# A change to a kernel

A Trainium2 kernel in raw Bass. Each change is traced through the code before it is run; then its result is given, and at the end why.

## The inputs

The reference program's inputs, by name, type and shape:

~~~text
L0_attn_x: float32 [16, 512, 128]
L0_attn_W_kv: float32 [128, 32]
L0_attn_g_kv: float32 [32]
L0_attn_W_kdec: float32 [32, 128]
L0_attn_W_vdec: float32 [32, 128]
L0_attn_W_q: float32 [128, 64]
L0_attn_W_qdec: float32 [64, 128]
L0_attn_W_krope: float32 [128, 512]
L0_attn_W_qrope: float32 [64, 512]
L0_attn_W_o: float32 [128, 128]
L0_ffn_router_w: float32 [16, 128]
L0_ffn_correction_bias: float32 [16]
L0_ffn_gate_w: float32 [16, 128, 32]
L0_ffn_up_w: float32 [16, 128, 32]
L0_ffn_down_w: float32 [16, 32, 128]
L0_ffn_shared_gate_w: float32 [256, 128]
L0_ffn_shared_up_w: float32 [256, 128]
L0_ffn_shared_down_w: float32 [128, 256]
~~~

## The kernel

This version passes the check below. Parts that the changes do not touch are left out, as marked.

~~~python
import concourse.bass as bass
from concourse import mybir
from contextlib import ExitStack
B, T, C = 16, 512, 128
NH, HD, RD = 16, 8, 32
FD = HD + RD
QR, KR = 64, 32
E, NG, HE = 16, 4, 32
EG = E // NG
TOPG, TOPK = 2, 4
HS = 256
P = 128
NT = T // P
RMS_EPS, LN_EPS = 1e-6, 1e-5
BH = P // FD
FR = BH * FD
SLOTS = (2 * NH + BH - 1) // BH * BH
FB = SLOTS // BH
HG = 4
GROUPS = NH // HG
PAIRS = NH // 2
SCALE = 1.0 / float(FD) ** 0.5
HIDDEN = -1e30
SLOT = 32
VW = HD + 1
PS = 5
MAX_STEPS = (((0, 3, 0),), ((0, 2, 0), (0, 0, 384)), ((1, 3, 0),), ((1, 2, 0), (1, 0, 384)),
             ((0, 1, 0), (1, 1, 256)))
EXP_STEPS = (((0, 0, 0),), ((0, 1, 0), (0, 3, 384)), ((1, 0, 0),), ((1, 1, 0), (1, 3, 384)),
             ((0, 2, 0), (1, 2, 256)))
SB = PS * PAIRS
HALVES = 2
CHUNKS = 6
AHEAD = 13
def steady_steps():
    at = [[] for _ in range(SB)]
    def put(step, *item):
        at[step].append(item)
# ... lines 39 to 71 left out
STEADY = steady_steps()
ITEMS = {phase: [item for item in STEADY if item[1] in batches] for phase, batches in
         (("before", (1,)), ("first", (0, 1)), ("steady", (-1, 0, 1)), ("last", (-1, 0)), ("after", (-1,)))}
SCRATCH = ("turn_x", "latents", "k_rope", "q_rope", "contents", "features", "turn_heads",
           "project_out", "turn_x1", "logits")
SCRATCH_BANKS = (2, 3)
def scratch_uses(b, phase):
    def uses(p):
        return [item for item in ITEMS[p] if item[0] in SCRATCH]
    n0, n1, n2, n3 = (len(uses(p)) // 2 for p in ("before", "first", "steady", "last"))
    start = {"before": 0, "first": n0, "steady": n2 * (b - 1) + (n0 + n1), "last": n0 + n1 + n2 * (B - 2),
             "after": n0 + n1 + n2 * (B - 2) + n3}[phase]
    return {item: (n % 2, start + (n // 2 + 1)) for n, item in enumerate(uses(phase))}
def slots_of(n, i, half):
    heads = [h for h in range(NH * half // HALVES, NH * (half + 1) // HALVES) if (n * NH + h) % BH == i]
    return heads[0], heads[-1] + 1, (n * NH + heads[0]) // BH, (n * NH + heads[-1]) // BH + 1
STACKED = 16 * CHUNKS * BH
def after(engine, semaphore, value):
    if not isinstance(value, int) or value > 0:
        engine.wait_ge(semaphore, value)
def mla_moe_kernel(nc, x, w_qkv, w_kvdec, g_kv, w_qdec, w_krope, w_qrope, w_o, router, bias,
                   gate, up, down, sgate, sup, sdown, cos, sin, out, x1_dram, x1t_dram, cw_dram):
    f32, f32r, bf16 = mybir.dt.float32, mybir.dt.float32r, mybir.dt.bfloat16
    ALU, ACT, AX = mybir.AluOpType, mybir.ActivationFunctionType, mybir.AxisListType
    ctx = ExitStack()
    def sb(name, shape, dt=f32):
        return ctx.enter_context(nc.sbuf_tensor(name, shape, dt))
    def sem(name):
        return ctx.enter_context(nc.semaphore(name))
    with ctx:
# ... lines 102 to 113 left out
        ident = sb("ident", [P, P])
# ... lines 115 to 117 left out
        mhalf = sb("mhalf", [P, NT])
        tick = sb("tick", [P, 2])
# ... lines 120 to 126 left out
        feat = sb("feat", [P, 2, SLOTS, FD])
        turned = [sb("tk", [P, NH, RD]), sb("tq", [P, NH, RD])]
        hi = sb("hi", [P, FB, T], f32r)
        lo = sb("lo", [P, FB, T], f32r)
# ... lines 131 to 140 left out
        st6 = sb("st6", [P, NT, 6])
        mv = sb("mv", [P, NT, 2])
        ve = sb("ve", [P, NT])
        rstd = sb("rstd", [P, NT])
# ... lines 145 to 159 left out
        psum = ctx.enter_context(nc.psum_tensor("psum", [P, 8, T], f32))
# ... lines 161 to 163 left out
        CONSTS = 9
# ... lines 165 to 193 left out
        s_cw = sem("expert_weights_ready")
# ... lines 195 to 198 left out
        FE = E * HE
        FH = FE + HS
        HB = FH // P
        arena = probs[:, :, :, :].rearrange("p a s t -> p (a s t)")
        taken = [0]
        def view(size):
            taken[0] += size
            return arena[:, taken[0] - size:taken[0]]
        wge, wue, wsh, wdn = view(FE), view(FE), view(2 * HS), view(FH)
        xd = [view(NT * C).rearrange("p (n d) -> p n d", n=NT) for _ in range(2)]
        xdt = [view(T) for _ in range(2)]
        cwd = [view(NT * E).rearrange("p (n e) -> p n e", n=NT) for _ in range(2)]
        act_out = [view(FH) for _ in range(2)]
        hid = [view(FH) for _ in range(2)]
        hidt = [view(FH).rearrange("p (k t) -> p k t", k=HB) for _ in range(2)]
        zd = [view(NT * C).rearrange("p (n d) -> p n d", n=NT) for _ in range(2)]
        yd = [v[:, :, :] for v in (xn, x1)]
        s_we = sem("expert_matrices_loaded")
        s_dx = [sem(f"chunk_loaded{q}") for q in range(2)]
        s_g = sem("gates_made")
        s_u = sem("hidden_made")
        s_act = sem("gates_activated")
        s_hid = sem("hidden_multiplied")
        s_hw = sem("hidden_weighted")
        s_ht = sem("hidden_transposed")
        s_hta = sem("hidden_copied_by_scalar")
        s_htv = sem("hidden_copied_by_vector")
        s_yd = sem("down_projected")
        s_zd = sem("residual_added")
        s_vd = sem("chunk_variance_ready")
        s_rd = sem("chunk_rstd_ready")
        s_od = sem("chunk_normalised")
        s_out = [sem(f"chunk_stored{q}") for q in range(2)]
        s_dvd = sem("dve_chain_of_experts")
        block = ctx.enter_context(nc.Block())
        @block.sync
        def _(sp):
            for dst, src in ((wqkv[:, :], w_qkv), (wkvd[QR:QR + KR, 0:2 * P], w_kvdec), (gkv[QR:QR + KR, :], g_kv),
# ... lines 237 to 240 left out
                             (sin_sb[:, :, :], sin.rearrange("(n p) d -> p n d", p=P))):
                sp.dma_start(dst, src).then_inc(s_w, 16)
            def attend(b, phase):
                use = scratch_uses(b, phase)
                for item in ITEMS[phase]:
                    kind, d, u, k = item
                    c = b + d
                    if kind == "load_x":
                        after(sp, s_qct, c)
                        sp.dma_start(xn[:, :, :], x[c].rearrange("(n p) d -> p n d", p=P)).then_inc(s_x, 16)
                    elif kind == "load_residual":
                        after(sp, s_x1, NT * c)
                        sp.dma_start(xr[:, :, :], x[c].rearrange("(n p) d -> p n d", p=P)).then_inc(s_xr, 16)
                    elif kind == "stack":
                        if k == 0:
                            if u == 0:
                                n, made = use[("features", 1, NT - 1, 2)]
                                after(sp, s_read[n], made)
                            after(sp, s_exp, SB * c - (SB // 2 if u == 0 else 0))
                        n, part = k // 3, k % 3
                        stack, source = ((ks, (hi, lo, hi)), (qs, (hi, hi, lo)))[n]
                        for i in range(BH):
                            h0, h1, f0, f1 = slots_of(n, i, u)
                            sp.dma_start(stack[part * FD:part * FD + FD, h0:h1:BH, :].bitcast(f32),
                                         source[part][i * FD:i * FD + FD, f0:f1, :].bitcast(f32)).then_inc(s_stk[u], 16)
                    elif kind == "rows":
                        after(sp, s_mh, GROUPS * c + u + 1)
                        after(sp, s_ml, GROUPS * c + u + 1)
                        for n in range(2):
                            sp.dma_start(qs[3 * FD + n:3 * FD + n + 1, HG * u:HG * u + HG, :].bitcast(f32),
                                         rows[:, 0, n, :].bitcast(f32)).then_inc(s_row[u], 16)
                    elif kind == "turn_x1":
                        after(sp, s_x1, NT * c + NT)
                        sp.dma_start(x1_dram[c].rearrange("(n p) d -> p n d", p=P), x1[:, :, :]).then_inc(s_kept, 16)
                    elif kind == "logits":
                        n, made = use[("turn_x1", -1, 0, 0)]
                        after(sp, s_read[n], made)
                        sp.dma_start(x1t_dram[c], x1t[:, :]).then_inc(s_keptt, 16)
                    elif kind == "route" and u == 6:
                        after(sp, s_cw, c + 1)
                        sp.dma_start(cw_dram[c], cw[:, :, :].rearrange("p n e -> p (n e)")).then_inc(s_keptw, 16)
            attend(-1, "before")
            attend(0, "first")
# ... lines 284 to 291 left out
            for dst, src in ((wge, gate), (wue, up), (wsh[:, 0:HS], sgate), (wsh[:, HS:], sup),
                             (wdn[:, 0:FE].rearrange("p (k c) -> p k c", c=C), down.rearrange("(k p) c -> p k c", p=P)),
                             (wdn[:, FE:].rearrange("p (k c) -> p k c", c=C), sdown.rearrange("(k p) c -> p k c", p=P))):
                sp.dma_start(dst, src).then_inc(s_we, 16)
            with sp.Fori(0, B // 2) as i:
                for q in range(2):
                    b = 2 * i + q
                    sp.wait_ge(s_u, NT * 2 * i)
                    sp.wait_ge(s_zd, NT * 2 * i)
                    sp.dma_start(xd[q], x1_dram[b].rearrange("(n p) d -> p n d", p=P)).then_inc(s_dx[q], 16)
                    sp.dma_start(xdt[q], x1t_dram[b]).then_inc(s_dx[q], 16)
                    sp.dma_start(cwd[q].rearrange("p n e -> p (n e)"), cw_dram[b]).then_inc(s_dx[q], 16)
                for q in range(2):
                    b = 2 * i + q
                    sp.wait_ge(s_od, NT * b + NT)
                    sp.dma_start(out[b].rearrange("(n p) d -> p n d", p=P), yd[q]).then_inc(s_out[q], 16)
            for q in range(2):
                sp.wait_ge(s_out[q], 16 * (B // 2))
        @block.gpsimd
        def _(pool):
            pool.memset(ident[:, :], 0.0).then_inc(s_zero, 1)
            pool.memset(identb[:, :], 0.0).then_inc(s_zero, 1)
            pool.memset(maskb[:, :], 0.0).then_inc(s_zero, 1)
            pool.memset(lower[:, :, :], 0.0).then_inc(s_zero, 1)
            pool.memset(feat[:, :, 2 * NH:, :], 0.0).then_inc(s_zero, 1)
            pool.memset(ones[:, :], 1.0).then_inc(s_const, 1)
            pool.memset(mhalf[:, :], -0.5).then_inc(s_const, 1)
            pool.wait_ge(s_zero, 5)
            for m in (ident, identb):
                pool.affine_select(out=m[:, :], in_=m[:, :], compare_op=ALU.not_equal, fill=1.0, base=0,
                                   pattern=[[-1, P]], channel_multiplier=1).then_inc(s_const, 1)
            pool.affine_select(out=maskb[:, :], in_=maskb[:, :], compare_op=ALU.is_ge, fill=HIDDEN, base=0,
                               pattern=[[-1, P]], channel_multiplier=1).then_inc(s_const, 1)
            pool.affine_select(out=lower[:, :, :], in_=lower[:, :, :], compare_op=ALU.is_ge, fill=1.0, base=0,
                               pattern=[[-1, E], [1, E]], channel_multiplier=0).then_inc(s_const, 1)
            def attend(b, phase):
                use = scratch_uses(b, phase)
                for item in ITEMS[phase]:
                    kind, d, u, k = item
                    c = b + d
                    if kind == "contents":
                        if u == 0:
                            after(pool, s_va, c)
                        after(pool, s_ms, NT * c + u + 1)
                        pool.tensor_tensor(out=rr[:, u:u + 1], in0=ms[:, u:u + 1], in1=mhalf[:, 0:1],
                                           op=ALU.pow).then_inc(s_rr, 1)
                    elif kind in ("k_rope", "q_rope"):
                        n = kind == "q_rope"
                        bank, made = use[item]
                        after(pool, s_read[bank], made)
                        rope = feat[:, u % 2, NH * n:NH * n + NH, HD:]
                        pool.tensor_tensor(out=rope, in0=rope, in1=turned[n][:, :, :], op=ALU.add).then_inc(s_rope, 1)
                    elif kind == "values":
                        after(pool, s_pv, GROUPS * c)
                        after(pool, s_vn, NT * c + NT)
                        pool.tensor_tensor(out=va[:, :, 0:NH * VW].rearrange("p n (h d) -> p n h d", h=NH)[:, :, :, 0:HD],
                                           in0=vn[:, :, :, :], in1=rr[:, :].unsqueeze(2).unsqueeze(3).to_broadcast([P, NT, NH, HD]),
                                           op=ALU.mult).then_inc(s_va, 1)
                    elif kind == "exp" and k == PS - 1:
                        after(pool, s_msk, 3 * (PAIRS * c + u))
                        after(pool, s_exp, PS * (PAIRS * c + u) + PS)
                        pool.tensor_tensor(out=tick[:, 1:2], in0=mhalf[:, 0:1], in1=mhalf[:, 0:1], op=ALU.add)
                        at = probs[:, (u // 2) % 2, :, :]
                        s = PS * (u % 2)
                        for part in (at[:, s:s + 4, 0:P], at[:, s + 1:s + 4:2, 3 * P:4 * P],
                                     at[:, s + 4, :].rearrange("p (a c) -> p a c", a=2)[:, :, 0:P]):
                            pool.affine_select(out=part, in_=part, compare_op=ALU.is_ge, fill=0.0, base=0,
                                               pattern=[[0, part.shape[1]], [1, P]],
                                               channel_multiplier=-1).then_inc(s_msk, 1)
                    elif kind == "x1":
                        after(pool, s_var, c + 1)
                        pool.tensor_tensor(out=rstd[:, :], in0=ve[:, :], in1=mhalf[:, :], op=ALU.pow).then_inc(s_rstd, 1)
            attend(-1, "before")
            attend(0, "first")
# ... lines 366 to 369 left out
            with pool.Fori(0, B // 2) as i:
                for q in range(2):
                    pool.wait_ge(s_dx[q], 48 * i + 48)
                    for t in range(NT):
                        n = NT * (2 * i + q) + t
                        pool.wait_ge(s_hid, 2 * n + 2)
                        h = hid[t % 2][:, 0:FE].rearrange("p (e k) -> p e k", e=E)
                        pool.tensor_tensor(out=h, in0=h, in1=cwd[q][:, t, :].unsqueeze(2).to_broadcast([P, E, HE]),
                                           op=ALU.mult).then_inc(s_hw, 1)
                    pool.wait_ge(s_vd, 2 * i + q + 1)
                    pool.tensor_tensor(out=rstd[:, :], in0=ve[:, :], in1=mhalf[:, :], op=ALU.pow).then_inc(s_rd, 1)
        @block.scalar
        def _(act):
            act.wait_ge(s_const, CONSTS)
            def attend(b, phase):
                use = scratch_uses(b, phase)
                for item in ITEMS[phase]:
                    kind, d, u, k = item
                    c = b + d
                    if item in use:
                        n, made = use[item]
                        bank = psum[:, SCRATCH_BANKS[n], :]
                    if kind == "turn_x":
                        after(act, s_made[n], made)
                        act.activation(xt[:, :], bank, ACT.Copy).then_inc(s_read[n], 1)
                    elif kind == "latents":
                        after(act, s_made[n], made)
                        act.activation(qct[:, :], bank[0:QR + KR, :], ACT.Copy).then_inc(s_qct, 1)
                        act.activation(sq[:, :], bank[0:QR + KR, :], ACT.Square).then_inc(s_read[n], 1)
                    elif kind == "contents":
                        after(act, s_va, c)
                        after(act, s_rr, NT * c + u + 1)
                        parts = bank[:, 0:3 * P].rearrange("p (n h d) -> p n h d", n=3, h=NH)
                        act.activation(vn[:, u, :, :], parts[:, 2, :, :], ACT.Copy).then_inc(s_vn, 1)
                        act.activation(feat[:, u % 2, NH:2 * NH, 0:HD], parts[:, 0, :, :], ACT.Copy)
                        act.activation(feat[:, u % 2, 0:NH, 0:HD], parts[:, 1, :, :], ACT.Copy,
                                       scale=rr[:, u:u + 1]).then_inc(s_read[n], 1)
                    elif kind == "features":
                        if u == 0 and k == 0:
                            for half in range(HALVES):
                                after(act, s_stk[half], STACKED * c)
                        after(act, s_made[n], made)
                        f0, f1 = 4 * k, min(4 * k + 4, FB)
                        act.activation(hi[0:FR, f0:f1, u * P:u * P + P],
                                       bank[0:FR, 0:(f1 - f0) * P].rearrange("p (f t) -> p f t", t=P),
                                       ACT.Copy).then_inc(s_hi, 1)
                    elif kind == "exp":
                        m = PS * u + k
                        if m % (2 * PS) == 0:
                            after(act, s_pv, GROUPS * c + u // 2 - 1)
                        after(act, s_st, SB * c + m + 1)
                        act.activation(probs[:, (u // 2) % 2, PS * (u % 2) + k, :], psum[:, 4 + m % 2, :], ACT.Exp,
                                       scale=SCALE).then_inc(s_exp, 1)
                    elif kind == "rows":
                        after(act, s_row[(u - 1) % GROUPS], 32 * c + 32 if u else 32 * c)
                        after(act, s_nmt, GROUPS * c + u + 1)
                        act.activation(rows[:, 0, 0, :], psum[0:HG, 7, :], ACT.Copy).then_inc(s_mh, 1)
                    elif kind == "pv":
                        after(act, s_otr, GROUPS * c + u)
                        after(act, s_pv, GROUPS * c + u + 1)
                        act.activation(ot[:, :], psum[:, 6, :], ACT.Copy).then_inc(s_oc, 1)
                    elif kind == "turn_heads":
                        after(act, s_keptt, 16 * c)
                        after(act, s_made[n], made)
                        act.activation(ont[:, :], bank, ACT.Copy).then_inc(s_read[n], 1)
                    elif kind == "turn_x1":
                        after(act, s_made[n], made)
                        act.activation(x1t[:, :], bank, ACT.Copy).then_inc(s_read[n], 1)
                    elif kind == "logits":
                        after(act, s_cw, c)
                        after(act, s_made[n], made)
                        act.activation(sc[:, :, :], bank[:, 0:NT * E].rearrange("p (n e) -> p n e", n=NT), ACT.Exp,
                                       scale=-1.0).then_inc(s_read[n], 1)
# ... lines 443 to 448 left out
            def copy_hidden(n, t):
                act.wait_ge(s_ht, n + 1)
                act.activation(hidt[t % 2][:, 0:4, :], psum[:, 6, :].rearrange("p (k t) -> p k t", k=4),
                               ACT.Copy).then_inc(s_hta, 1)
            with act.Fori(0, B // 2) as i:
                for m in range(2 * NT):
                    n = 2 * NT * i + m
                    p = m % 2
                    act.wait_ge(s_g, n + 1)
                    act.wait_ge(s_hid, 2 * (n - 1) if m >= 2 else 2 * NT * 2 * i)
                    act.activation(act_out[p][:, 0:FE], psum[:, 3 * p, :], ACT.Silu).then_inc(s_act, 1)
                    if m:
                        copy_hidden(n - 1, m - 1)
                    act.wait_ge(s_u, n + 1)
                    act.activation(act_out[p][:, FE:FH], psum[:, 3 * p + 2, 0:HS], ACT.Silu).then_inc(s_act, 1)
                copy_hidden(2 * NT * i + 2 * NT - 1, 2 * NT - 1)
        @block.vector
        def _(dve):
# ... lines 467 to 469 left out
            dve.tensor_scalar(wkvg[QR:QR + KR, :], wkvd[QR:QR + KR, 0:2 * P], gkv[QR:QR + KR, 0:1], None,
                              ALU.mult).then_inc(s_const, 1)
            LINKS = 37
            def attend(b, phase):
                use = scratch_uses(b, phase)
                linked = [0]
                def link(ins):
                    linked[0] += 1
                    ins.then_inc(s_dve, 1)
                    after(dve, s_dve, LINKS * (b - 1) + linked[0])
                def ranks(out_, mine, other, gt, eq, low):
                    dve.tensor_tensor(gt, other, mine, ALU.is_gt)
                    link(dve.tensor_tensor(eq, other, mine, ALU.is_equal))
                    link(dve.tensor_tensor(eq, eq, low, ALU.mult))
                    link(dve.tensor_tensor(gt, gt, eq, ALU.add))
                    link(dve.tensor_reduce(out_, gt, AX.X, ALU.add))
                for item in ITEMS[phase]:
# ... lines 487 to 491 left out
                    if kind in ("k_rope", "q_rope"):
# ... lines 493 to 496 left out
                        H = RD // 2
# ... lines 498 to 594 left out
                    elif kind == "route":
# ... lines 596 to 601 left out
                        dve.tensor_tensor(cw[:, :, :], rank[:, :, :], wsum[:, 1, :].unsqueeze(2).to_broadcast([P, NT, E]),
                                          ALU.mult).then_inc(s_cw, 1)
                assert linked[0] in (0, LINKS)
            attend(-1, "before")
# ... lines 606 to 610 left out
            DLINKS = 4
            with dve.Fori(0, B // 2) as i:
                linkd = [0]
                def linkx(ins):
                    linkd[0] += 1
                    ins.then_inc(s_dvd, 1)
                    dve.wait_ge(s_dvd, DLINKS * i + linkd[0])
                def down_out(m):
                    n, q, t = 2 * NT * i + m, m // NT, m % NT
                    dve.wait_ge(s_ht, n + 1)
                    dve.tensor_copy(hidt[m % 2][:, 4:HB, :],
                                    psum[:, 7, 0:HS].rearrange("p (k t) -> p k t", k=HB - 4)).then_inc(s_htv, 1)
                    dve.wait_ge(s_yd, n + 1)
                    dve.tensor_tensor(zd[q][:, t, :], psum[:, 7, HS:HS + C], xd[q][:, t, :], ALU.add).then_inc(s_zd, 1)
                def norm(q):
                    b = 2 * i + q
                    dve.wait_ge(s_zd, NT * b + NT)
                    for t in range(NT):
                        a = dve.bn_stats(st6[:, t, :], zd[q][:, t, :])
                    linkx(a)
                    dve.tensor_copy(tick[:, 0:1], mhalf[:, 0:1])
                    for t in range(NT):
                        a = dve.bn_aggr(mv[:, t, :], st6[:, t, :])
                    linkx(a)
                    dve.tensor_scalar(ve[:, :].unsqueeze(2), mv[:, :, 1:2], LN_EPS, None, ALU.add).then_inc(s_vd, 1)
                    dve.wait_ge(s_rd, b + 1)
                    dve.wait_ge(s_out[q], 16 * i)
                    for t in range(NT):
                        dve.tensor_scalar(yd[q][:, t, :], zd[q][:, t, :], mv[:, t, 0:1], rstd[:, t:t + 1],
                                          ALU.subtract, ALU.mult).then_inc(s_od, 1)
                for m in range(2 * NT):
                    n, p = 2 * NT * i + m, m % 2
                    if m % NT == 0:
                        dve.wait_ge(s_dx[m // NT], 48 * i + 48)
                    if m:
                        down_out(m - 1)
                    dve.wait_ge(s_ht, n - 1 if m >= 2 else 2 * NT * i)
                    for c in range(2):
                        dve.wait_ge(s_act, 2 * n + c + 1)
                        dve.wait_ge(s_u, n + 1)
                        a, b_, src = ((0, FE, psum[:, 3 * p + 1, :]), (FE, FH, psum[:, 3 * p + 2, HS:]))[c]
                        dve.tensor_tensor(hid[p][:, a:b_], src, act_out[p][:, a:b_], ALU.mult).then_inc(s_hid, 1)
                    if m == NT:
                        norm(0)
                down_out(2 * NT - 1)
                norm(1)
                assert linkd[0] == DLINKS
        @block.tensor
        def _(pe):
            pe.wait_ge(s_w, 16 * 11)
            pe.wait_ge(s_const, CONSTS)
            def attend(b, phase):
                use = scratch_uses(b, phase)
                def wait_use(item):
                    after(pe, s_read[use[item][0]], use[item][1])
                for item in ITEMS[phase]:
# ... lines 667 to 781 left out
            pe.wait_ge(s_we, 16 * 6)
            pe.wait_ge(s_mxr, SB * B)
            pe.wait_ge(s_exp, SB * B)
            pe.wait_ge(s_on, GROUPS * B)
            pe.wait_ge(s_cw, B)
            def gates(i, m):
                q, t, p = m // NT, m % NT, m % 2
                if t == 0:
                    pe.wait_ge(s_dx[q], 48 * i + 48)
                pe.wait_ge(s_hid, 2 * (2 * NT * i + m - 1) if m >= 2 else 2 * 2 * NT * i)
                pe.matmul(psum[:, 3 * p, :], xdt[q][:, t * P:t * P + P], wge, start=True, stop=True).then_inc(s_g, 1)
            def ups(m):
                q, t, p = m // NT, m % NT, m % 2
                pe.matmul(psum[:, 3 * p + 1, :], xdt[q][:, t * P:t * P + P], wue, start=True, stop=True)
                pe.matmul(psum[:, 3 * p + 2, :], xdt[q][:, t * P:t * P + P], wsh, start=True, stop=True).then_inc(s_u, 1)
            with pe.Fori(0, B // 2) as i:
                gates(i, 0)
                ups(0)
                for m in range(2 * NT):
                    n, p = 2 * NT * i + m, m % 2
                    pe.wait_ge(s_hw, n + 1)
                    pe.wait_ge(s_hta, n)
                    pe.wait_ge(s_zd, n)
                    for k in range(HB):
                        a = pe.transpose(psum[:, 6 + k // 4, (k % 4) * P:(k % 4) * P + P],
                                         hid[p][:, k * P:k * P + P], ident[:, :])
                    a.then_inc(s_ht, 1)
                    if m + 1 < 2 * NT:
                        gates(i, m + 1)
                    pe.wait_ge(s_hta, n + 1)
                    pe.wait_ge(s_htv, n + 1)
                    for k in range(HB):
                        a = pe.matmul(psum[:, 7, HS:HS + C], hidt[p][:, k, :], wdn[:, k * C:k * C + C],
                                      start=k == 0, stop=k == HB - 1)
                    a.then_inc(s_yd, 1)
                    if m + 1 < 2 * NT:
                        ups(m + 1)
def kernel(**inputs):
    import numpy as _np
    import concourse.bacc as _bacc
    from concourse import mybir as _mybir
    from concourse.bass_utils import run_bass_kernel_spmd as _run
    f = {k.split("_", 2)[2]: _np.asarray(v) for k, v in inputs.items() if k.startswith("L0_ffn")}
    a = {k.split("_", 2)[2]: _np.asarray(v) for k, v in inputs.items() if k.startswith("L0_attn")}
    inv_freq = 1.0 / 10000.0 ** (_np.arange(0, RD, 2, dtype=_np.float32) / RD)
    freqs = _np.outer(_np.arange(T, dtype=_np.float32), inv_freq)
    emb = _np.concatenate([freqs, freqs], -1)
    sign = _np.where(_np.arange(RD) < RD // 2, -1.0, 1.0)
    arrays = {
        "x": a["x"],
        "w_qkv": _np.concatenate([a["W_q"], a["W_kv"]], 1),
        "w_kvdec": _np.concatenate([a["W_kdec"], a["W_vdec"]], 1),
        "g_kv": a["g_kv"].reshape(KR, 1),
        "w_qdec": a["W_qdec"],
        "w_krope": a["W_krope"],
        "w_qrope": a["W_qrope"],
        "w_o": a["W_o"],
        "router": f["router_w"].T,
        "bias": f["correction_bias"],
        "gate": f["gate_w"].transpose(1, 0, 2).reshape(C, E * HE),
        "up": f["up_w"].transpose(1, 0, 2).reshape(C, E * HE),
        "down": f["down_w"].reshape(E * HE, C),
        "sgate": f["shared_gate_w"].T,
        "sup": f["shared_up_w"].T,
        "sdown": f["shared_down_w"].T,
        "cos": _np.cos(emb).astype(_np.float32),
        "sin": (_np.sin(emb) * sign).astype(_np.float32),
    }
    nc = _bacc.Bacc("TRN2", target_bir_lowering=False, num_devices=1)
    f32 = _mybir.dt.float32
    sent, args = {}, []
    for name, v in arrays.items():
        sent["in_" + name] = _np.ascontiguousarray(v)
        args.append(nc.dram_tensor("in_" + name, v.shape, f32, kind="ExternalInput").ap())
    args.append(nc.dram_tensor("out_0", (B, T, C), f32, kind="ExternalOutput").ap())
    args.append(nc.dram_tensor("x1_kept", (B, T, C), f32, kind="Internal").ap())
    args.append(nc.dram_tensor("x1t_kept", (B, C, T), f32, kind="Internal").ap())
    args.append(nc.dram_tensor("weights_kept", (B, P, NT * E), f32, kind="Internal").ap())
    mla_moe_kernel(nc, *args)
    r = _run(nc, [sent], core_ids=[0])
    return r.results[0]["out_0"]
~~~

## The check

Each version is built for the chip and then run in the instruction-level simulator with its race detector on. The run must end, and the outputs must be finite and agree with the reference within bounds. A version can fail by a data race, a semaphore race, a deadlock, NaN or inf, wrong values, a read of memory that it has not written, or a refusal by the build. The simulator fills memory that was never written with NaN and refuses most reads of bytes that still belong to an earlier tile. The race detector takes semaphore waits and drains, with what follows from them, as order. Queue order serves between TensorE's matmuls and transposes, except in the row-tile case below; on another engine it does not order a compute instruction's write after an earlier compute instruction's read, whatever the distance. It also counts as data races, when nothing orders them, two engines on one PSUM bank and 32-partition quadrant, reads included; two matmuls from different row tiles of one tiling mode into one bank and quadrant; and two Pool instructions in which different Q7 cores both read or both write the same 16 partitions, the cores being counted from each operand's start partition. A wait on an engine's compute instruction covers its earlier compute instructions. Most reads of SBUF or PSUM bytes last written under another tensor's name are refused, padding included.

## Change 1, to the kernel above

~~~diff
--- before.py
+++ after.py
@@ -86,6 +86,23 @@
     heads = [h for h in range(NH * half // HALVES, NH * (half + 1) // HALVES) if (n * NH + h) % BH == i]
     return heads[0], heads[-1] + 1, (n * NH + heads[0]) // BH, (n * NH + heads[-1]) // BH + 1
 STACKED = 16 * CHUNKS * BH
+FE = E * HE
+FH = FE + HS
+HB = FH // P
+ROUTED = FE // P
+def chunk_items():
+    items = []
+    for n, block in enumerate([*range(ROUTED, HB), *range(ROUTED)]):
+        items.append(("hidden", n, block))
+        if n >= HB - NT:
+            items.append(("down", n - (HB - NT), 0))
+        if n == 3:
+            items.append(("split", 0, 0))
+    items += [("weights", 0, 0), ("norm", 0, 0)]
+    return items
+CHUNK_ITEMS = chunk_items()
+def count_of(c):
+    return c // 2 + 1
 def after(engine, semaphore, value):
     if not isinstance(value, int) or value > 0:
         engine.wait_ge(semaphore, value)
@@ -196,34 +213,44 @@
         s_keptt = sem("x1t_stored")
         s_keptw = sem("expert_weights_stored")
         s_dve = sem("dve_chain")
-        FE = E * HE
-        FH = FE + HS
-        HB = FH // P
         arena = probs[:, :, :, :].rearrange("p a s t -> p (a s t)")
         taken = [0]
         def view(size):
             taken[0] += size
             return arena[:, taken[0] - size:taken[0]]
-        wge, wue, wsh, wdn = view(FE), view(FE), view(2 * HS), view(FH)
+        w_in, wdn = view(3 * T).rearrange("p (n d) -> p n d", n=3), view(FH)
         xd = [view(NT * C).rearrange("p (n d) -> p n d", n=NT) for _ in range(2)]
         xdt = [view(T) for _ in range(2)]
         cwd = [view(NT * E).rearrange("p (n e) -> p n e", n=NT) for _ in range(2)]
-        act_out = [view(FH) for _ in range(2)]
-        hid = [view(FH) for _ in range(2)]
-        hidt = [view(FH).rearrange("p (k t) -> p k t", k=HB) for _ in range(2)]
-        zd = [view(NT * C).rearrange("p (n d) -> p n d", n=NT) for _ in range(2)]
+        act_out = [view(T) for _ in range(2)]
+        spare = feat[:, :, :, :].rearrange("p a s d -> p (a s d)")
+        hid = [view(T) for _ in range(9)] + [spare[:, n * T:n * T + T] for n in range(3)]
+        hid = [hid[0:HB], hid[HB:2 * HB]]
+        picks = spare[0:E, 3 * T:4 * T]
+        zd = [v[:, :, :].rearrange("p h d -> p (h d)").rearrange("p (n d) -> p n d", n=NT) for v in turned]
         yd = [v[:, :, :] for v in (xn, x1)]
+        w_hi, w_lo = hi[:, 0:3, :], lo[:, 0:3, :]
+        x_hi, x_lo = ([v[:, 3 + q, :] for q in range(2)] for v in (hi, lo))
+        cw_hi, cw_lo = ([v[0:E, 5 + q, :] for q in range(2)] for v in (hi, lo))
+        picks_r = hi[0:E, 7, :]
         s_we = sem("expert_matrices_loaded")
-        s_dx = [sem(f"chunk_loaded{q}") for q in range(2)]
+        s_pick = sem("picks_made")
+        s_wh = sem("expert_matrices_high")
+        s_wl = sem("expert_matrices_low")
+        s_dxt = [sem(f"chunk_x1t_loaded{q}") for q in range(2)]
+        s_dx = [sem(f"chunk_x1_loaded{q}") for q in range(2)]
+        s_xh = sem("chunk_high_ready")
+        s_xl = sem("chunk_low_ready")
+        s_ct = sem("chunk_weights_transposed")
+        s_ch = sem("chunk_weights_high")
+        s_cl = sem("chunk_weights_low")
         s_g = sem("gates_made")
-        s_u = sem("hidden_made")
+        s_u = sem("ups_made")
+        s_cb = sem("weights_spread")
         s_act = sem("gates_activated")
-        s_hid = sem("hidden_multiplied")
-        s_hw = sem("hidden_weighted")
-        s_ht = sem("hidden_transposed")
-        s_hta = sem("hidden_copied_by_scalar")
-        s_htv = sem("hidden_copied_by_vector")
-        s_yd = sem("down_projected")
+        s_hu = sem("hidden_multiplied")
+        s_hid = sem("hidden_weighted")
+        s_dn = sem("down_projected")
         s_zd = sem("residual_added")
         s_vd = sem("chunk_variance_ready")
         s_rd = sem("chunk_rstd_ready")
@@ -289,22 +316,30 @@
             sp.wait_ge(s_keptt, 16 * B)
             sp.wait_ge(s_keptw, 16 * B)
             sp.wait_ge(s_pv, GROUPS * B)
-            for dst, src in ((wge, gate), (wue, up), (wsh[:, 0:HS], sgate), (wsh[:, HS:], sup),
+            for dst, src in ((w_in[:, 0, :], gate), (w_in[:, 1, :], up), (w_in[:, 2, 0:HS], sgate), (w_in[:, 2, HS:], sup),
                              (wdn[:, 0:FE].rearrange("p (k c) -> p k c", c=C), down.rearrange("(k p) c -> p k c", p=P)),
                              (wdn[:, FE:].rearrange("p (k c) -> p k c", c=C), sdown.rearrange("(k p) c -> p k c", p=P))):
                 sp.dma_start(dst, src).then_inc(s_we, 16)
-            with sp.Fori(0, B // 2) as i:
-                for q in range(2):
-                    b = 2 * i + q
-                    sp.wait_ge(s_u, NT * 2 * i)
-                    sp.wait_ge(s_zd, NT * 2 * i)
-                    sp.dma_start(xd[q], x1_dram[b].rearrange("(n p) d -> p n d", p=P)).then_inc(s_dx[q], 16)
-                    sp.dma_start(xdt[q], x1t_dram[b]).then_inc(s_dx[q], 16)
-                    sp.dma_start(cwd[q].rearrange("p n e -> p (n e)"), cw_dram[b]).then_inc(s_dx[q], 16)
-                for q in range(2):
-                    b = 2 * i + q
-                    sp.wait_ge(s_od, NT * b + NT)
-                    sp.dma_start(out[b].rearrange("(n p) d -> p n d", p=P), yd[q]).then_inc(s_out[q], 16)
+            def chunk(c, q):
+                if not isinstance(c, int) or c + 1 < B:
+                    after(sp, s_u, HB * c)
+                    after(sp, s_ct, c)
+                    sp.dma_start(xdt[1 - q], x1t_dram[c + 1]).then_inc(s_dxt[1 - q], 16)
+                    sp.dma_start(cwd[1 - q].rearrange("p n e -> p (n e)"), cw_dram[c + 1]).then_inc(s_dxt[1 - q], 16)
+                    after(sp, s_zd, c)
+                    sp.dma_start(xd[1 - q], x1_dram[c + 1].rearrange("(n p) d -> p n d", p=P)).then_inc(s_dx[1 - q], 16)
+                if not isinstance(c, int) or c >= 1:
+                    after(sp, s_od, NT * c)
+                    sp.dma_start(out[c - 1].rearrange("(n p) d -> p n d", p=P), yd[1 - q]).then_inc(s_out[1 - q], 16)
+            chunk(-1, 1)
+            chunk(0, 0)
+            chunk(1, 1)
+            with sp.Fori(1, B // 2 - 1) as i:
+                chunk(2 * i, 0)
+                chunk(2 * i + 1, 1)
+            chunk(B - 2, 0)
+            chunk(B - 1, 1)
+            chunk(B, 0)
             for q in range(2):
                 sp.wait_ge(s_out[q], 16 * (B // 2))
         @block.gpsimd
@@ -367,17 +402,27 @@
                 attend(b, "steady")
             attend(B - 1, "last")
             attend(B, "after")
-            with pool.Fori(0, B // 2) as i:
-                for q in range(2):
-                    pool.wait_ge(s_dx[q], 48 * i + 48)
-                    for t in range(NT):
-                        n = NT * (2 * i + q) + t
-                        pool.wait_ge(s_hid, 2 * n + 2)
-                        h = hid[t % 2][:, 0:FE].rearrange("p (e k) -> p e k", e=E)
-                        pool.tensor_tensor(out=h, in0=h, in1=cwd[q][:, t, :].unsqueeze(2).to_broadcast([P, E, HE]),
-                                           op=ALU.mult).then_inc(s_hw, 1)
-                    pool.wait_ge(s_vd, 2 * i + q + 1)
+            pool.wait_ge(s_cw, B)
+            pool.memset(picks, 1.0).then_inc(s_pick, 1)
+            pool.wait_ge(s_pick, 1)
+            pool.affine_select(out=picks, in_=picks, compare_op=ALU.is_ge, fill=0.0, base=0,
+                               pattern=[[1, FE]], channel_multiplier=-HE).then_inc(s_pick, 1)
+            pool.wait_ge(s_pick, 2)
+            pool.affine_select(out=picks, in_=picks, compare_op=ALU.is_ge, fill=0.0, base=HE - 1,
+                               pattern=[[-1, FE]], channel_multiplier=HE).then_inc(s_pick, 1)
+            def chunk(c, q):
+                if not isinstance(c, int) or c >= 1:
+                    after(pool, s_vd, c)
                     pool.tensor_tensor(out=rstd[:, :], in0=ve[:, :], in1=mhalf[:, :], op=ALU.pow).then_inc(s_rd, 1)
+            chunk(-1, 1)
+            chunk(0, 0)
+            chunk(1, 1)
+            with pool.Fori(1, B // 2 - 1) as i:
+                chunk(2 * i, 0)
+                chunk(2 * i + 1, 1)
+            chunk(B - 2, 0)
+            chunk(B - 1, 1)
+            chunk(B, 0)
         @block.scalar
         def _(act):
             act.wait_ge(s_const, CONSTS)
@@ -446,22 +491,32 @@
                 attend(b, "steady")
             attend(B - 1, "last")
             attend(B, "after")
-            def copy_hidden(n, t):
-                act.wait_ge(s_ht, n + 1)
-                act.activation(hidt[t % 2][:, 0:4, :], psum[:, 6, :].rearrange("p (k t) -> p k t", k=4),
-                               ACT.Copy).then_inc(s_hta, 1)
-            with act.Fori(0, B // 2) as i:
-                for m in range(2 * NT):
-                    n = 2 * NT * i + m
-                    p = m % 2
-                    act.wait_ge(s_g, n + 1)
-                    act.wait_ge(s_hid, 2 * (n - 1) if m >= 2 else 2 * NT * 2 * i)
-                    act.activation(act_out[p][:, 0:FE], psum[:, 3 * p, :], ACT.Silu).then_inc(s_act, 1)
-                    if m:
-                        copy_hidden(n - 1, m - 1)
-                    act.wait_ge(s_u, n + 1)
-                    act.activation(act_out[p][:, FE:FH], psum[:, 3 * p + 2, 0:HS], ACT.Silu).then_inc(s_act, 1)
-                copy_hidden(2 * NT * i + 2 * NT - 1, 2 * NT - 1)
+            act.wait_ge(s_we, 16 * 6)
+            act.activation(w_hi, w_in, ACT.Copy).then_inc(s_wh, 1)
+            act.wait_ge(s_pick, 3)
+            act.activation(picks_r, picks, ACT.Copy).then_inc(s_wh, 1)
+            def chunk(c, q):
+                for kind, n, block in CHUNK_ITEMS:
+                    if kind == "split" and (not isinstance(c, int) or c + 1 < B):
+                        after(act, s_dxt[1 - q], 32 * count_of(c + 1))
+                        after(act, s_u, HB * c)
+                        act.activation(x_hi[1 - q], xdt[1 - q], ACT.Copy).then_inc(s_xh, 1)
+                    elif kind == "weights" and (not isinstance(c, int) or c + 1 < B):
+                        after(act, s_ct, c + 2)
+                        act.activation(cw_hi[1 - q], psum[0:E, 4, :], ACT.Copy).then_inc(s_ch, 1)
+                    elif kind == "hidden" and (not isinstance(c, int) or 0 <= c < B):
+                        after(act, s_hu, HB * c + n - 1)
+                        after(act, s_g, HB * c + n + 1)
+                        act.activation(act_out[n % 2], psum[:, n % 2, :], ACT.Silu).then_inc(s_act, 1)
+            chunk(-1, 1)
+            chunk(0, 0)
+            chunk(1, 1)
+            with act.Fori(1, B // 2 - 1) as i:
+                chunk(2 * i, 0)
+                chunk(2 * i + 1, 1)
+            chunk(B - 2, 0)
+            chunk(B - 1, 1)
+            chunk(B, 0)
         @block.vector
         def _(dve):
             dve.memset(ks[96:P, :, :].bitcast(f32), 1.0).then_inc(s_const, 1)
@@ -608,53 +663,58 @@
                 attend(b, "steady")
             attend(B - 1, "last")
             attend(B, "after")
-            DLINKS = 4
-            with dve.Fori(0, B // 2) as i:
-                linkd = [0]
-                def linkx(ins):
-                    linkd[0] += 1
+            dve.wait_ge(s_wh, 1)
+            dve.tensor_tensor(w_lo, w_in, w_hi.bitcast(f32), ALU.subtract).then_inc(s_wl, 1)
+            DLINKS = 2
+            def chunk(c, q):
+                def link(ins, n):
                     ins.then_inc(s_dvd, 1)
-                    dve.wait_ge(s_dvd, DLINKS * i + linkd[0])
-                def down_out(m):
-                    n, q, t = 2 * NT * i + m, m // NT, m % NT
-                    dve.wait_ge(s_ht, n + 1)
-                    dve.tensor_copy(hidt[m % 2][:, 4:HB, :],
-                                    psum[:, 7, 0:HS].rearrange("p (k t) -> p k t", k=HB - 4)).then_inc(s_htv, 1)
-                    dve.wait_ge(s_yd, n + 1)
-                    dve.tensor_tensor(zd[q][:, t, :], psum[:, 7, HS:HS + C], xd[q][:, t, :], ALU.add).then_inc(s_zd, 1)
-                def norm(q):
-                    b = 2 * i + q
-                    dve.wait_ge(s_zd, NT * b + NT)
-                    for t in range(NT):
-                        a = dve.bn_stats(st6[:, t, :], zd[q][:, t, :])
-                    linkx(a)
-                    dve.tensor_copy(tick[:, 0:1], mhalf[:, 0:1])
-                    for t in range(NT):
-                        a = dve.bn_aggr(mv[:, t, :], st6[:, t, :])
-                    linkx(a)
-                    dve.tensor_scalar(ve[:, :].unsqueeze(2), mv[:, :, 1:2], LN_EPS, None, ALU.add).then_inc(s_vd, 1)
-                    dve.wait_ge(s_rd, b + 1)
-                    dve.wait_ge(s_out[q], 16 * i)
-                    for t in range(NT):
-                        dve.tensor_scalar(yd[q][:, t, :], zd[q][:, t, :], mv[:, t, 0:1], rstd[:, t:t + 1],
-                                          ALU.subtract, ALU.mult).then_inc(s_od, 1)
-                for m in range(2 * NT):
-                    n, p = 2 * NT * i + m, m % 2
-                    if m % NT == 0:
-                        dve.wait_ge(s_dx[m // NT], 48 * i + 48)
-                    if m:
-                        down_out(m - 1)
-                    dve.wait_ge(s_ht, n - 1 if m >= 2 else 2 * NT * i)
-                    for c in range(2):
-                        dve.wait_ge(s_act, 2 * n + c + 1)
-                        dve.wait_ge(s_u, n + 1)
-                        a, b_, src = ((0, FE, psum[:, 3 * p + 1, :]), (FE, FH, psum[:, 3 * p + 2, HS:]))[c]
-                        dve.tensor_tensor(hid[p][:, a:b_], src, act_out[p][:, a:b_], ALU.mult).then_inc(s_hid, 1)
-                    if m == NT:
-                        norm(0)
-                down_out(2 * NT - 1)
-                norm(1)
-                assert linkd[0] == DLINKS
+                    after(dve, s_dvd, DLINKS * (c - 1) + n)
+                for kind, n, block in CHUNK_ITEMS:
+                    if kind == "split" and (not isinstance(c, int) or c + 1 < B):
+                        after(dve, s_xh, c + 2)
+                        dve.tensor_tensor(x_lo[1 - q], xdt[1 - q], x_hi[1 - q].bitcast(f32), ALU.subtract).then_inc(s_xl, 1)
+                    elif kind == "weights" and (not isinstance(c, int) or c + 1 < B):
+                        after(dve, s_ch, c + 2)
+                        dve.tensor_tensor(cw_lo[1 - q], psum[0:E, 4, :], cw_hi[1 - q].bitcast(f32),
+                                          ALU.subtract).then_inc(s_cl, 1)
+                    elif kind == "hidden" and (not isinstance(c, int) or 0 <= c < B):
+                        after(dve, s_act, HB * c + n + 1)
+                        after(dve, s_u, HB * c + n + 1)
+                        h = hid[q][block]
+                        dve.tensor_tensor(h, psum[:, 2 + n % 2, :], act_out[n % 2], ALU.mult).then_inc(s_hu, 1)
+                        if block < ROUTED:
+                            after(dve, s_hu, HB * c + n + 1)
+                            after(dve, s_cb, ROUTED * c + block + 1)
+                            dve.tensor_tensor(h, psum[:, 4 + block % 2, :], h, ALU.mult).then_inc(s_hid, 1)
+                    elif kind == "norm" and (not isinstance(c, int) or c >= 1):
+                        after(dve, s_dx[1 - q], 16 * count_of(c - 1))
+                        after(dve, s_dn, NT * c)
+                        dve.tensor_tensor(zd[1 - q], psum[:, 6 + 1 - q, :].rearrange("p (n d) -> p n d", n=NT), xd[1 - q],
+                                          ALU.add).then_inc(s_zd, 1)
+                        after(dve, s_zd, c)
+                        for t in range(NT):
+                            a = dve.bn_stats(st6[:, t, :], zd[1 - q][:, t, :])
+                        link(a, 1)
+                        dve.tensor_copy(tick[:, 0:1], mhalf[:, 0:1])
+                        for t in range(NT):
+                            a = dve.bn_aggr(mv[:, t, :], st6[:, t, :])
+                        link(a, 2)
+                        dve.tensor_scalar(ve[:, :].unsqueeze(2), mv[:, :, 1:2], LN_EPS, None, ALU.add).then_inc(s_vd, 1)
+                        after(dve, s_out[1 - q], 16 * (count_of(c - 1) - 1))
+                        after(dve, s_rd, c)
+                        for t in range(NT):
+                            dve.tensor_scalar(yd[1 - q][:, t, :], zd[1 - q][:, t, :], mv[:, t, 0:1], rstd[:, t:t + 1],
+                                              ALU.subtract, ALU.mult).then_inc(s_od, 1)
+            chunk(-1, 1)
+            chunk(0, 0)
+            chunk(1, 1)
+            with dve.Fori(1, B // 2 - 1) as i:
+                chunk(2 * i, 0)
+                chunk(2 * i + 1, 1)
+            chunk(B - 2, 0)
+            chunk(B - 1, 1)
+            chunk(B, 0)
         @block.tensor
         def _(pe):
             pe.wait_ge(s_w, 16 * 11)
@@ -779,43 +839,61 @@
                 attend(b, "steady")
             attend(B - 1, "last")
             attend(B, "after")
-            pe.wait_ge(s_we, 16 * 6)
             pe.wait_ge(s_mxr, SB * B)
             pe.wait_ge(s_exp, SB * B)
             pe.wait_ge(s_on, GROUPS * B)
             pe.wait_ge(s_cw, B)
-            def gates(i, m):
-                q, t, p = m // NT, m % NT, m % 2
-                if t == 0:
-                    pe.wait_ge(s_dx[q], 48 * i + 48)
-                pe.wait_ge(s_hid, 2 * (2 * NT * i + m - 1) if m >= 2 else 2 * 2 * NT * i)
-                pe.matmul(psum[:, 3 * p, :], xdt[q][:, t * P:t * P + P], wge, start=True, stop=True).then_inc(s_g, 1)
-            def ups(m):
-                q, t, p = m // NT, m % NT, m % 2
-                pe.matmul(psum[:, 3 * p + 1, :], xdt[q][:, t * P:t * P + P], wue, start=True, stop=True)
-                pe.matmul(psum[:, 3 * p + 2, :], xdt[q][:, t * P:t * P + P], wsh, start=True, stop=True).then_inc(s_u, 1)
-            with pe.Fori(0, B // 2) as i:
-                gates(i, 0)
-                ups(0)
-                for m in range(2 * NT):
-                    n, p = 2 * NT * i + m, m % 2
-                    pe.wait_ge(s_hw, n + 1)
-                    pe.wait_ge(s_hta, n)
-                    pe.wait_ge(s_zd, n)
-                    for k in range(HB):
-                        a = pe.transpose(psum[:, 6 + k // 4, (k % 4) * P:(k % 4) * P + P],
-                                         hid[p][:, k * P:k * P + P], ident[:, :])
-                    a.then_inc(s_ht, 1)
-                    if m + 1 < 2 * NT:
-                        gates(i, m + 1)
-                    pe.wait_ge(s_hta, n + 1)
-                    pe.wait_ge(s_htv, n + 1)
-                    for k in range(HB):
-                        a = pe.matmul(psum[:, 7, HS:HS + C], hidt[p][:, k, :], wdn[:, k * C:k * C + C],
-                                      start=k == 0, stop=k == HB - 1)
-                    a.then_inc(s_yd, 1)
-                    if m + 1 < 2 * NT:
-                        ups(m + 1)
+            pe.wait_ge(s_we, 16 * 6)
+            pe.wait_ge(s_wl, 1)
+            pe.wait_ge(s_wh, 2)
+            def split_product(dst, cols, q):
+                which, at = cols // T, slice(cols % T, cols % T + P)
+                pe.matmul(dst, w_hi[:, which, at], x_hi[q], start=True, stop=False)
+                pe.matmul(dst, w_hi[:, which, at], x_lo[q], start=False, stop=False)
+                return pe.matmul(dst, w_lo[:, which, at], x_hi[q], start=False, stop=True)
+            def chunk(c, q):
+                for kind, n, block in CHUNK_ITEMS:
+                    if kind == "weights" and (not isinstance(c, int) or c + 1 < B):
+                        after(pe, s_dxt[1 - q], 32 * count_of(c + 1))
+                        after(pe, s_hid, ROUTED * c + ROUTED - 1)
+                        for t in range(NT):
+                            a = pe.transpose(psum[0:E, 4, t * P:t * P + P], cwd[1 - q][:, t, :], ident[:, :])
+                        a.then_inc(s_ct, 1)
+                    elif kind == "hidden" and (not isinstance(c, int) or 0 <= c < B):
+                        if n == 0:
+                            after(pe, s_xl, c + 1)
+                        at = block * P if block < ROUTED else 2 * T + (block - ROUTED) * P
+                        step = T if block < ROUTED else HS
+                        after(pe, s_act, HB * c + n - 1)
+                        split_product(psum[:, n % 2, :], at, q).then_inc(s_g, 1)
+                        after(pe, s_hu, HB * c + n - 1)
+                        split_product(psum[:, 2 + n % 2, :], at + step, q).then_inc(s_u, 1)
+                        if block < ROUTED:
+                            if block == 0:
+                                after(pe, s_cl, c + 1)
+                            after(pe, s_hid, ROUTED * c + block - 1)
+                            cols = slice(block * P, block * P + P)
+                            dst = psum[:, 4 + block % 2, :]
+                            pe.matmul(dst, picks_r[:, cols], cw_hi[q], start=True, stop=False)
+                            pe.matmul(dst, picks_r[:, cols], cw_lo[q], start=False, stop=True).then_inc(s_cb, 1)
+                    elif kind == "down" and (not isinstance(c, int) or c >= 1):
+                        if n == 0:
+                            after(pe, s_hu, HB * c)
+                            after(pe, s_hid, ROUTED * c)
+                            after(pe, s_zd, c - 2)
+                        for k in range(HB):
+                            a = pe.matmul(psum[:, 6 + 1 - q, n * P:n * P + P], hid[1 - q][k][:, n * P:n * P + P],
+                                          wdn[:, k * C:k * C + C], start=k == 0, stop=k == HB - 1)
+                        a.then_inc(s_dn, 1)
+            chunk(-1, 1)
+            chunk(0, 0)
+            chunk(1, 1)
+            with pe.Fori(1, B // 2 - 1) as i:
+                chunk(2 * i, 0)
+                chunk(2 * i + 1, 1)
+            chunk(B - 2, 0)
+            chunk(B - 1, 1)
+            chunk(B, 0)
 def kernel(**inputs):
     import numpy as _np
     import concourse.bacc as _bacc
~~~

### Trace

1. Hunks in order.
- Module level: `FE=512`, `FH=768`, `HB=6`, `ROUTED=4`, a new `CHUNK_ITEMS`, and `count_of`.
- Buffers: arena views on `probs`; `hid` partly on `feat`, `zd` on `turned`, splits on `hi`/`lo`; new semaphores.
- SP: loads run one chunk ahead, stores one behind; static chunks -1, 0, 1, 14, 15, 16 around `Fori(1, 7)`.
- Pool: builds `picks`, keeps `rstd`, drops the weighting.
- ACT: `w_hi`, `picks_r`, `x_hi`, `cw_hi`, Silu from banks 0/1.
- DVE: low parts, products with banks 2/3 and 4/5, norm from banks 6/7.
- PE: f32r split products, a spread of the weights, down products; the hidden transposes are gone.

2. Items. The blocks run 4,5,0,1,2,3 at n=0..5. `down` 0..3 follows n=2..5, `split` follows n=3, then `weights` and `norm`. Static calls and the loop cover -1..16, and the loop gives 2..13. Hidden runs for 0..15, down and norm for c=1..16 on data c-1. Nothing is skipped.

3. Space. Arena: 1536+768+1024+1024+128+1024+9*512=10112 elements. The old views also sum to 10112 (2304+1024+1024+128+3*1536+1024), so the arena demand is unchanged. `feat` has 2*33*40=2640 per partition and `spare` ends at 2048. `hi`/`lo` have FB=11 and index 7 is the highest. `turned` gives 16*32=512=NT*C. All fit.

4. Do the aliases overwrite live data? SP waits `s_pv, GROUPS * B` before `s_we`; scores need the stacks, so the stack DMAs have read `hi`/`lo` by then. ACT waits `s_we` before `w_hi`; DVE waits `s_wh` before `w_lo`. Pool waits `s_cw, B` before the `picks` memset, and the last route follows all feature work. `turned`: DVE's first `zd` follows PE's `s_wh, 2`, hence ACT's `s_pick, 3`, hence Pool after its ropes. Parts of attend are left out; the printed waits carry this. Each new view is read under the tensor name that wrote it.

5. Mask. `picks[e,f]` stays 1 for f-32e>=0 and 31+32e-f>=0, which is 32 columns per expert. Waits `s_pick` 1 and 2 separate the three Pool operations, and ACT waits 3. `picks_r` [16,128] times `cw_hi` [16,512] gives the weight per hidden row and token. The transposed `cwd[:, t, :]` puts tokens at t*128+p, matching `x1t`. Values agree.

6. Split product. Routed: `at=block*128`, up at +512, so `which` is 0 and 1. Shared: 1024+0/128, up at +256, so `which`=2 with offsets 256 and 384, matching `sup`. Three products are w_hi x_hi, w_hi x_lo, w_lo x_hi; both operands are f32r. Down uses f32 `hid` and f32 `wdn`, with wdn blocks 0..3 routed and 4..5 shared, matching `hid[q][block]`. Each DVE operation takes at most one PSUM input, so the PSUM input rule holds.

7. Banks 0..3. For c=0, n=0 and 1 pass without a wait. For n=2 the gate needs `s_act>=1`, so bank 0 has been read; up needs `s_hu>=1`, so bank 2 has been read. For c=2, n=0: `s_act>=11`, which is chunk 1 n=4, same parity. ACT's `act_out[0]` waits `s_hu>=11` too. Last, c=15, n=5: 94, which is n=3. Two engines never hold one bank.

8. Banks 4/5. The block 2 spread waits `s_hid>=4c+1`, block 0's weighting. The `weights` transposes into bank 4 wait `4c+3`, block 2; block 3 is in bank 5. ACT reads after `s_ct>=c+2`, DVE after `s_ch>=c+2`, and PE block 0 of the next chunk waits `s_cl>=c+1` with its own c. For c=-1 these are 1, 1 and then 1. The Trainium skill's PSUM page makes bank and quadrant the unit of collision, and every handover here has a semaphore.

9. Banks 6/7. At c, down writes bank 7-q, last used for data c-3, whose `s_zd` count is c-2: the line `after(pe, s_zd, c - 2)`. At c=4 it is 2, right. Each group finishes its k loop before the next start, so a start clearing the bank's bits loses no partial sum.

10. Is hidden data overwritten while down reads it? `hid[q]` for chunk c was read in PE chunk c-1. DVE waits `s_u>=6c+1`, after those PE downs. Down waits `s_hu, HB*c` and `s_hid, ROUTED*c`, so shared and routed blocks are complete, at c=16 with 96 and 64.

11. Loads. SP at c=1 waits `s_u>=6`: PE had waited `s_xl>=1`, which followed DVE's and ACT's reads of `xdt[0]`. `s_ct>=1` frees `cwd[0]`. `s_zd>=1` frees `xd[0]`. Two DMAs share `s_dxt`, but consumers wait for the full 32 per chunk; the next pair is issued only after both consumers passed. Counts: `count_of` gives 1,1,2,2,..8. In the loop (2i+1)//2+1=i+1 and (2i-1)//2+1=i, right for i>=1.

12. Splits. `x_hi[1-q]` at c waits `s_u>=6c`, the last reader's chunk c-1. `cw_hi` waits the transposes, issued after chunk c-1's spreads. The low parts follow through `s_xh` and `s_ch`.

13. Does DVE's `zd[1-q]` write race with the normalising reads two chunks back? Queue order on DVE does not serve. At c=16 there is no split in chunk 15 to bring SP's `s_od` wait. However DVE waits on its own `s_hu` in chunk 15, an instruction later than the chunk 14 reads; that covers them. For early c, `s_zd` self-waits and links do the same for `mv` and `st6`. Pool's `rstd` write waits `s_vd>=c`, later than the previous reads. `yd` waits `s_out` for 16*(count-1): 0 at c=1,2 and 16 at c=3.

14. Is there a cycle? SP chunk c-1 ends on `s_od, NT*(c-1)`, given by DVE norm at c-1 with no need of chunk c's loads. It then issues `xdt(c+1)` after `s_u>=6c`, and ACT's split in chunk c can proceed. DVE norm c needs `s_dn>=4c`, reached before PE's `weights`; `xd(c-1)` was issued in SP chunk c-2. DVE's `weights` needs PE transposes, which wait only for `s_hid` and the load. No cycle. Final `s_out` reaches 128 on each.

15. Weighing. No fault was found. The riskiest access is the reuse of bank 4 by transposes, closed by `after(pe, s_hid, ROUTED * c + ROUTED - 1)` and `s_cl`; next is the `zd` rewrite, closed by DVE's own `s_hu` waits. Residual doubt: floor division of a loop value in `count_of` and the left-out attend lines. The forecast is a pass.

Verdict before the run: it passes the check (chance of passing: 82 in 100).

### Result

The version passed the check.

## Why change 1 passed

A near version deadlocked:

~~~text
DeadlockException: Deadlock detected!
simulate(): machine quiescent with 45 timeline(s) still parked — deadlock:
  core 0 I-1464: parked on SemWait { wait: SyncWait { sync_type: semaphore, id: 153, ant_name: Some("chunk_weights_transposed"), wait_mode: sem_ge_imm, wait_value: Some(2), wait_reg: None }, receive_overhead_ns: 8 }
  core 0 I-2842: parked on SemWait { wait: SyncWait { sync_type: semaphore, id: 158, ant_name: Some("weights_spread"), wait_mode: sem_ge_imm, wait_value: Some(2), wait_reg: None }, receive_overhead_ns: 7 }
[cut]
~~~

From that version to this one:

~~~diff
--- before.py
+++ after.py
@@ -99,5 +99,5 @@
         if n == 3:
             items.append(("split", 0, 0))
-    items.append(("norm", 0, 0))
+    items += [("weights", 0, 0), ("norm", 0, 0)]
     return items
 CHUNK_ITEMS = chunk_items()
@@ -502,6 +502,7 @@
                         after(act, s_u, HB * c)
                         act.activation(x_hi[1 - q], xdt[1 - q], ACT.Copy).then_inc(s_xh, 1)
+                    elif kind == "weights" and (not isinstance(c, int) or c + 1 < B):
                         after(act, s_ct, c + 2)
-                        act.activation(cw_hi[1 - q], psum[0:E, 5, :], ACT.Copy).then_inc(s_ch, 1)
+                        act.activation(cw_hi[1 - q], psum[0:E, 4, :], ACT.Copy).then_inc(s_ch, 1)
                     elif kind == "hidden" and (not isinstance(c, int) or 0 <= c < B):
                         after(act, s_hu, HB * c + n - 1)
@@ -674,6 +675,7 @@
                         after(dve, s_xh, c + 2)
                         dve.tensor_tensor(x_lo[1 - q], xdt[1 - q], x_hi[1 - q].bitcast(f32), ALU.subtract).then_inc(s_xl, 1)
+                    elif kind == "weights" and (not isinstance(c, int) or c + 1 < B):
                         after(dve, s_ch, c + 2)
-                        dve.tensor_tensor(cw_lo[1 - q], psum[0:E, 5, :], cw_hi[1 - q].bitcast(f32),
+                        dve.tensor_tensor(cw_lo[1 - q], psum[0:E, 4, :], cw_hi[1 - q].bitcast(f32),
                                           ALU.subtract).then_inc(s_cl, 1)
                     elif kind == "hidden" and (not isinstance(c, int) or 0 <= c < B):
@@ -852,9 +854,9 @@
             def chunk(c, q):
                 for kind, n, block in CHUNK_ITEMS:
-                    if kind == "split" and (not isinstance(c, int) or c + 1 < B):
+                    if kind == "weights" and (not isinstance(c, int) or c + 1 < B):
                         after(pe, s_dxt[1 - q], 32 * count_of(c + 1))
-                        after(pe, s_hid, ROUTED * c)
-                        for t in range(NT):
-                            a = pe.transpose(psum[0:E, 5, t * P:t * P + P], cwd[1 - q][:, t, :], ident[:, :])
+                        after(pe, s_hid, ROUTED * c + ROUTED - 1)
+                        for t in range(NT):
+                            a = pe.transpose(psum[0:E, 4, t * P:t * P + P], cwd[1 - q][:, t, :], ident[:, :])
                         a.then_inc(s_ct, 1)
                     elif kind == "hidden" and (not isinstance(c, int) or 0 <= c < B):
@@ -871,6 +873,4 @@
                                 after(pe, s_cl, c + 1)
                             after(pe, s_hid, ROUTED * c + block - 1)
-                            if block == 1:
-                                after(pe, s_cl, c + 2 if not isinstance(c, int) else min(c + 2, B))
                             cols = slice(block * P, block * P + P)
                             dst = psum[:, 4 + block % 2, :]
~~~

PE's transposes of the next chunk's expert weights feed a ring through ACT and DVE back to PE, so their place in PE's order decides. In the near version they ran at the `split` item, after hidden n=3. But n=3 is block 1, whose spread first waited `after(pe, s_cl, c + 2 ...)`. At c=0 that is `s_cl` 2, which needs `s_ch` 2 and `s_ct` 2, and the second `s_ct` comes from transposes standing later in PE's own queue.

The message fits: one instruction is parked on `chunk_weights_transposed` 2, likely ACT's `after(act, s_ct, c + 2)`. The other is parked on `weights_spread` 2, likely DVE's `ROUTED * c + block + 1` with block 1. PE's own park is likely among the cut lines.

The passing version removes the block 1 wait and puts the work under `weights`, after hidden n=5. `s_cl` is then waited for only by the next chunk's block 0, with `c + 1`. The transposes use bank 4, and `after(pe, s_hid, ROUTED * c + ROUTED - 1)` waits until DVE has weighted block 2, that bank's last user. Block 3 sits in bank 5. These rules come from the code; that a bank and quadrant may not be shared by two engines at once is in the PSUM page and the check.

The trace in hindsight. The forecast was right. Step 14 decided it, with step 8 for bank 4: PE's transposes wait only for `s_hid` and the load, and `s_cl` is needed one chunk later. Recounted: `s_hid` 4c+3 means blocks 0, 1 and 2 are weighted; at c=-1 the counts are `s_ct` 1, `s_ch` 1, then `s_cl` 1. Step 4 rested partly on left-out attend lines, for the last uses of `hi`, `lo`, `feat` and `turned`. The result settles, for the simulator, the doubts about floor division of a loop value in `count_of` and about those left-out lines. No run on a chip is shown.

To carry over. When work for the next chunk is prepared inside the current chunk's item list, check on each engine that the producing item stands before any wait that depends on it through the other engines, and that the borrowed PSUM bank's last reader is waited for.
